# Attention stage: the head-normalising multiply (reciprocal sums times gated values, into hT) moves from the GpSimd queue to the Vector queue

A Trainium2 kernel in raw Bass, reviewed for correctness before it was run.

## The reference

~~~python
import numpy as np
import jax
import jax.numpy as jnp
def _softmax(x, axis=-1):
    return jax.nn.softmax(x, axis=axis)
def _gelu(x):
    return jax.nn.gelu(x, approximate=True)
def _silu(x):
    return jax.nn.silu(x)
def _sigmoid(x):
    return jax.nn.sigmoid(x)
def _layernorm(x, axis=-1, eps=1e-05):
    m = jnp.mean(x, axis=axis, keepdims=True)
    v = jnp.var(x, axis=axis, keepdims=True)
    return (x - m) / jnp.sqrt(v + eps)
def _scatter_add(tgt, idx, src, axis=0):
    return tgt.at[idx].add(src)
def _segment_sum(src, seg, n):
    return jax.ops.segment_sum(src, seg, n)
kernel_name = 'mk_seq_preln_d2_jaxref_r8_7256ff'
def setup_inputs(seed: int=0):
    np.random.seed(seed)
    _w = jnp.asarray
    def _L0_attn_setup():
        import jax, jax.numpy as jnp
        import numpy as np
        HEADS = 16
        DIMS = [64, 64, 64, 64]
        EPS = 0.0001
        P_POW = 2
        def _cdist(Q, K):
            q2 = jnp.sum(Q * Q, axis=-1)
            k2 = jnp.sum(K * K, axis=-1)
            qk = jnp.einsum('hbtd,hbsd->hbts', Q, K)
            d2 = q2[..., :, None] + k2[..., None, :] - 2.0 * qk
            return jnp.sqrt(jnp.maximum(d2, 0.0))
        key = jax.random.key(seed)
        ks = jax.random.split(key, 4)
        b, t, d_in = (2, 256, 128)
        d_proj = HEADS * sum(DIMS)
        X = jax.random.normal(ks[0], (b, t, d_in), dtype=jnp.float32)
        W_in = jax.random.normal(ks[1], (d_in, d_proj), dtype=jnp.float32) * d_in ** (-0.5)
        b_in = jnp.zeros((d_proj,), dtype=jnp.float32)
        W_out = jax.random.normal(ks[2], (HEADS * DIMS[2], d_in), dtype=jnp.float32) * (HEADS * DIMS[2]) ** (-0.5)
        b_out = jnp.zeros((d_in,), dtype=jnp.float32)
        return {'X': X, 'W_in': W_in, 'b_in': b_in, 'W_out': W_out, 'b_out': b_out}
    _L0_attn_in = _L0_attn_setup()
    def _L0_ffn_setup():
        import jax, jax.numpy as jnp
        import numpy as np
        B, S, D = (4, 256, 128)
        EXP = 4
        H = EXP * D
        E = 8
        TOP_K = 2
        key = jax.random.key(seed)
        ks = jax.random.split(key, 8)
        scale1 = 1.0 / np.sqrt(D)
        scale2 = 1.0 / np.sqrt(H)
        x = jax.random.normal(ks[0], (B, S, D), dtype=jnp.float32)
        W1 = jax.random.uniform(ks[1], (E, D, H), jnp.float32, -scale1, scale1)
        b1 = jax.random.uniform(ks[2], (E, H), jnp.float32, -scale1, scale1)
        W2 = jax.random.uniform(ks[3], (E, H, D), jnp.float32, -scale2, scale2)
        b2 = jax.random.uniform(ks[4], (E, D), jnp.float32, -scale2, scale2)
        Wr = jax.random.uniform(ks[5], (D, E), jnp.float32, -scale1, scale1)
        br = jax.random.uniform(ks[6], (E,), jnp.float32, -scale1, scale1)
        return {'input_emb': x, 'W1': W1, 'b1': b1, 'W2': W2, 'b2': b2, 'Wr': Wr, 'br': br}
    _L0_ffn_in = _L0_ffn_setup()
    def _L1_attn_setup():
        import jax, jax.numpy as jnp
        import numpy as np
        EPS = 1e-06
        N_HEADS = 16
        def _heads(t, B, N, H, Dk):
            return t.reshape(B, N, H, Dk).transpose(0, 2, 1, 3)
        key = jax.random.key(seed)
        ks = jax.random.split(key, 5)
        B, N, D = (64, 64, 128)
        x = jax.random.normal(ks[0], (B, N, D), dtype=jnp.float32)
        s = 0.02
        W_q = jax.random.normal(ks[1], (D, D), dtype=jnp.float32) * s
        W_k = jax.random.normal(ks[2], (D, D), dtype=jnp.float32) * s
        W_v = jax.random.normal(ks[3], (D, D), dtype=jnp.float32) * s
        W_o = jax.random.normal(ks[4], (D, D), dtype=jnp.float32) * s
        z = jnp.zeros((D,), dtype=jnp.float32)
        return {'x': x, 'W_q': W_q, 'b_q': z, 'W_k': W_k, 'b_k': z, 'W_v': W_v, 'b_v': z, 'W_o': W_o, 'b_o': z}
    _L1_attn_in = _L1_attn_setup()
    def _L1_ffn_setup():
        import jax, jax.numpy as jnp
        import numpy as np
        CAPACITY_RATIO = 0.75
        key = jax.random.key(seed)
        k1, k2, k3 = jax.random.split(key, 3)
        B, L, D = (4, 1024, 128)
        x = jax.random.normal(k1, (B, L, D), dtype=jnp.float32)
        w_router = jax.random.normal(k2, (D,), dtype=jnp.float32) * 0.02
        w_block = jax.random.normal(k3, (D, D), dtype=jnp.float32) * 0.02
        return {'x': x, 'w_router': w_router, 'w_block': w_block}
    _L1_ffn_in = _L1_ffn_setup()
    _d = {'L0_attn_X': _L0_attn_in['X'], 'L0_attn_W_in': _L0_attn_in['W_in'], 'L0_attn_b_in': _L0_attn_in['b_in'], 'L0_attn_W_out': _L0_attn_in['W_out'], 'L0_attn_b_out': _L0_attn_in['b_out'], 'L0_ffn_W1': _L0_ffn_in['W1'], 'L0_ffn_b1': _L0_ffn_in['b1'], 'L0_ffn_W2': _L0_ffn_in['W2'], 'L0_ffn_b2': _L0_ffn_in['b2'], 'L0_ffn_Wr': _L0_ffn_in['Wr'], 'L0_ffn_br': _L0_ffn_in['br'], 'L1_attn_W_q': _L1_attn_in['W_q'], 'L1_attn_b_q': _L1_attn_in['b_q'], 'L1_attn_W_k': _L1_attn_in['W_k'], 'L1_attn_b_k': _L1_attn_in['b_k'], 'L1_attn_W_v': _L1_attn_in['W_v'], 'L1_attn_b_v': _L1_attn_in['b_v'], 'L1_attn_W_o': _L1_attn_in['W_o'], 'L1_attn_b_o': _L1_attn_in['b_o'], 'L1_ffn_w_router': _L1_ffn_in['w_router'], 'L1_ffn_w_block': _L1_ffn_in['w_block']}
    _x0 = _d['L0_attn_X']
    _d['L0_attn_X'] = jax.random.normal(jax.random.fold_in(jax.random.key(seed), 1), (8, 512, 128), dtype=_x0.dtype)
    del _x0
    return _d
def reference(L0_attn_X, L0_attn_W_in, L0_attn_b_in, L0_attn_W_out, L0_attn_b_out, L0_ffn_W1, L0_ffn_b1, L0_ffn_W2, L0_ffn_b2, L0_ffn_Wr, L0_ffn_br, L1_attn_W_q, L1_attn_b_q, L1_attn_W_k, L1_attn_b_k, L1_attn_W_v, L1_attn_b_v, L1_attn_W_o, L1_attn_b_o, L1_ffn_w_router, L1_ffn_w_block):
    def _L0_attn_ref(X, W_in, b_in, W_out, b_out):
        import jax, jax.numpy as jnp
        import numpy as np
        HEADS = 16
        DIMS = [64, 64, 64, 64]
        EPS = 0.0001
        P_POW = 2
        def _cdist(Q, K):
            q2 = jnp.sum(Q * Q, axis=-1)
            k2 = jnp.sum(K * K, axis=-1)
            qk = jnp.einsum('hbtd,hbsd->hbts', Q, K)
            d2 = q2[..., :, None] + k2[..., None, :] - 2.0 * qk
            return jnp.sqrt(jnp.maximum(d2, 0.0))
        b, t, _ = X.shape
        P = X @ W_in + b_in
        P = P.reshape(b, t, HEADS, sum(DIMS))
        P = jnp.transpose(P, (2, 0, 1, 3))
        splits = np.cumsum(DIMS)[:-1]
        Q, K, V, G = jnp.split(P, splits, axis=-1)
        W = jnp.power(EPS + _cdist(Q, K), -P_POW)
        W = W / (EPS + jnp.sum(W, axis=-1, keepdims=True))
        A = jnp.einsum('hbts,hbse->hbte', W, V)
        H = G * A
        H = jnp.transpose(H, (1, 2, 0, 3)).reshape(b, t, HEADS * DIMS[2])
        return H @ W_out + b_out
    def _L0_ffn_ref(input_emb, W1, b1, W2, b2, Wr, br):
        import jax, jax.numpy as jnp
        import numpy as np
        B, S, D = (4, 256, 128)
        EXP = 4
        H = EXP * D
        E = 8
        TOP_K = 2
        logits = jnp.einsum('bsd,de->bse', input_emb, Wr) + br
        route_w = jax.nn.softmax(logits, axis=-1)
        _, topk_idx = jax.lax.top_k(route_w, TOP_K)
        mask = jax.nn.one_hot(topk_idx, E, dtype=route_w.dtype).sum(-2)
        routed = route_w * mask
        routed = routed / routed.sum(axis=-1, keepdims=True)
        h = jax.nn.relu(jnp.einsum('bsd,edh->ebsh', input_emb, W1) + b1[:, None, None, :])
        expert_out = jnp.einsum('ebsh,ehd->ebsd', h, W2) + b2[:, None, None, :]
        return jnp.einsum('bse,ebsd->bsd', routed, expert_out)
    def _L1_attn_ref(x, W_q, b_q, W_k, b_k, W_v, b_v, W_o, b_o):
        import jax, jax.numpy as jnp
        import numpy as np
        EPS = 1e-06
        N_HEADS = 16
        def _heads(t, B, N, H, Dk):
            return t.reshape(B, N, H, Dk).transpose(0, 2, 1, 3)
        B, N, Dm = x.shape
        H = N_HEADS
        Dk = Dm // H
        q = _heads(x @ W_q.T + b_q, B, N, H, Dk)
        k = _heads(x @ W_k.T + b_k, B, N, H, Dk)
        v = _heads(x @ W_v.T + b_v, B, N, H, Dk)
        dec = jnp.exp(-jnp.arange(N, dtype=jnp.float32) / N)[None, None, :, None]
        qf = jax.nn.relu(q) * dec
        kf = jax.nn.relu(k) * dec
        KV = jnp.einsum('bhnd,bhne->bhde', kf, v)
        Ksum = kf.sum(axis=2)
        denom = jnp.einsum('bhnd,bhd->bhn', qf, Ksum) + EPS
        out = jnp.einsum('bhnd,bhde->bhne', qf, KV) / denom[..., None]
        out = out.transpose(0, 2, 1, 3).reshape(B, N, Dm)
        return out @ W_o.T + b_o
    def _L1_ffn_ref(x, w_router, w_block):
        import jax, jax.numpy as jnp
        import numpy as np
        CAPACITY_RATIO = 0.75
        B, L, D = x.shape
        k = max(1, int(L * CAPACITY_RATIO))
        scores = jnp.einsum('bld,d->bl', x, w_router)
        _, top_idx = jax.lax.top_k(scores, k)
        selected = jnp.take_along_axis(x, top_idx[:, :, None], axis=1)
        processed = jax.nn.gelu(jnp.einsum('bkd,de->bke', selected, w_block))
        batch_idx = jnp.arange(B)[:, None]
        out = x.at[batch_idx, top_idx].set(processed)
        return out
    x = L0_attn_X
    x = x + _L0_attn_ref(_layernorm(x, axis=-1), L0_attn_W_in, L0_attn_b_in, L0_attn_W_out, L0_attn_b_out)
    x = x + _L0_ffn_ref(_layernorm(x, axis=-1), L0_ffn_W1, L0_ffn_b1, L0_ffn_W2, L0_ffn_b2, L0_ffn_Wr, L0_ffn_br)
    x = x + _L1_attn_ref(_layernorm(x, axis=-1), L1_attn_W_q, L1_attn_b_q, L1_attn_W_k, L1_attn_b_k, L1_attn_W_v, L1_attn_b_v, L1_attn_W_o, L1_attn_b_o)
    x = x + _L1_ffn_ref(_layernorm(x, axis=-1), L1_ffn_w_router, L1_ffn_w_block)
    return x
_drawn_inputs = setup_inputs
def setup_inputs(seed=0):
    import zlib
    import numpy as np
    out = dict(_drawn_inputs(seed))
    spreads = {'L0_attn_b_in': (0.0, 0.1),
     'L0_attn_b_out': (0.0, 0.1),
     'L1_attn_b_q': (0.0, 0.482),
     'L1_attn_b_k': (0.0, 0.8),
     'L1_attn_b_v': (0.0, 0.284),
     'L1_attn_b_o': (0.0, 0.1)}
    factors = {'L1_attn_W_q': 3.341}
    for name, (base, spread) in spreads.items():
        noise = np.random.default_rng([zlib.crc32(name.encode()), seed]).standard_normal(out[name].shape)
        drawn = base * np.exp(spread * noise) if base else spread * noise
        out[name] = jnp.asarray(drawn.astype(out[name].dtype))
    for name, factor in factors.items():
        out[name] = (out[name] * factor).astype(out[name].dtype)
    return out
~~~

## The kernel before

This version passed the check below.

Parts that the change does not touch are left out, as marked.

~~~python
from contextlib import ExitStack
import numpy as np
import concourse.bass as bass
from concourse import mybir
ALU = mybir.AluOpType
ACT = mybir.ActivationFunctionType
AX = mybir.AxisListType
F32 = mybir.dt.float32
F32R = mybir.dt.float32r
P = 128
B, T, D = 8, 512, 128
NC = T // P
H0, E0 = 16, 64
PAIRS = H0 // 2
QUADS = H0 // 4
ATT_EPS = 1e-4
LN_EPS = 1e-5
NE, FF = 8, 512
NF = FF // P
TOP_K = 2
H1, E1 = 16, 8
LIN_EPS = 1e-6
KEEP = T * 3 // 4
NQ = B * QUADS
def build(nc, a, out):
    def scratch(name, shape):
        return nc.dram_tensor(name, shape, F32, kind="Internal").ap()
    x1 = scratch("x1", (B, P, NC, D))
    dsum = scratch("head_sums", (QUADS, 4, T))
    drec = scratch("head_recips", (QUADS, 2, 2, T))
    rwd = scratch("routing", (2, NE, T))
    build_attention(nc, a, x1, dsum, drec)
# ... lines 33 to 37 left out
def build_attention(nc, a, x1, dsum, drec):
    with ExitStack() as ctx:
        def sb(name, shape, dt=F32):
            return ctx.enter_context(nc.sbuf_tensor(name, shape, dt))
        def psum(name, shape):
            return ctx.enter_context(nc.psum_tensor(name, shape, F32))
        def sem(name):
            return ctx.enter_context(nc.semaphore(name))
# ... lines 46 to 68 left out
        k2 = sb("k2", [P, 2, 2, NC, 2])
        gT = sb("gT", [P, PAIRS, T])
        hT = sb("hT", [P, PAIRS, T])
        vt = sb("vt", [P, NC, H0 * E0])
        w = sb("w", [P, 2, 4, NC, T])
# ... lines 74 to 106 left out
        s_av = sem("s_av")
        s_gated = sem("s_gated")
        s_srow = sem("s_srow")
        s_sum_out = sem("s_sum_out")
        s_sum_in = sem("s_sum_in")
        s_rec = sem("s_rec")
        s_rec_out = sem("s_rec_out")
        s_bc = sem("s_bc")
        s_hT = sem("s_hT")
        s_xc = sem("s_xc")
        s_x1_out = sem("s_x1_out")
        N_IN = 5
        PERIODS = range(-1, NQ + 3)
        SLOTS = 4
        Q0, K0, G0, Q1, K1, G1 = range(6)
        def bank_uses(j, k):
            names = []
            b, q = divmod(j, QUADS)
            if j + 1 < NQ:
                names += [("p", j + 1, i) for i in (((Q0, K0, G0), (Q1, K1, G1), (), ())[k])]
            if k == 0 and 0 <= j - 2 < NQ:
                names.append(("sum", j - 2))
            if k == 1 and q == 1 and b < B:
                names += [("v", b, n) for n in range(4, 8)]
            if k == 1 and q == 2 and b >= 1:
                names.append(("out", b - 1))
            if k == 2 and j + 1 < NQ:
                names.append(("k2", j + 1))
            if k == 2 and q == 2 and b >= 1:
                names.append(("out_t", b - 1))
            if k == 2 and q == 2 and b + 1 < B:
                names += [("turn", b + 1, h) for h in range(2)]
            if k == 3 and q == 0 and b < B:
                names += [("v", b, n) for n in range(4)]
            return names
        use = {("turn", 0, 0): 0, ("turn", 0, 1): 1}
        for j in PERIODS:
            for k in range(SLOTS):
                for name in bank_uses(j, k):
                    use[name] = len(use)
        def weights_to_split():
            n, first = PAIRS * 3 * P, PAIRS * 3 * P // QUADS
            staged = w[:, 1].rearrange("p u c t -> p (u c t)")
            qkg = [m[:, :, :, :].rearrange("p g i e -> p (g i e)") for m in wqkg]
            return ((staged[:, 0:first], qkg[0][:, 0:first], qkg[1][:, 0:first]),
                    (staged[:, first:n], qkg[0][:, first:], qkg[1][:, first:]),
                    (staged[:, n:n + H0 * E0], wv[0][:, :], wv[1][:, :]))
        block = ctx.enter_context(nc.Block())
        @block.sync
        def _(sp):
            X = a["X"].rearrange("(b c p) d -> b p c d", c=NC, p=P)
            def load_x(tile, b, sem):
                sp.dma_start(tile[:, :, :], X[b]).then_inc(sem, 16)
            load_x(xa, 0, s_xa)
            sp.dma_start(ident[:, :], a["c_ident"]).then_inc(s_ident, 16)
            n = PAIRS * 3 * P
            staged = w[:, 1].rearrange("p u c t -> p (u c t)")
            W = a["W_qkg"].rearrange("p g i e -> p (g i e)")
            sp.dma_start(staged[:, 0:n // QUADS], W[:, 0:n // QUADS]).then_inc(s_w_in, 16)
            sp.dma_start(bqkg[:, :, :], a["b_qkg"]).then_inc(s_in, 16)
            sp.dma_start(nsel[:, :, :], a["c_nsel"]).then_inc(s_in, 16)
            sp.dma_start(bv[:, :], a["b_v"].partition_broadcast(P)).then_inc(s_in, 16)
            sp.dma_start(wout[:, :, :], a["W_out"].rearrange("(g p) d -> p g d", p=P)).then_inc(s_in, 16)
            sp.dma_start(bout[:, :], a["b_out"].rearrange("(p o) -> p o", o=1)).then_inc(s_in, 16)
            sp.dma_start(staged[:, n // QUADS:n], W[:, n // QUADS:]).then_inc(s_rest_in, 16)
            sp.dma_start(staged[:, n:n + H0 * E0], a["W_v"]).then_inc(s_rest_in, 16)
            load_x(xc, 0, s_xc)
            sp.wait_ge(s_xn, NC)
            load_x(xa, 1, s_xa)
            def normalizer(j):
                q = j % QUADS
                sp.wait_ge(s_srow, j + 1)
                sp.dma_start(dsum[q], srow[0:P:32, :]).then_inc(s_sum_out, 16)
                sp.wait_ge(s_sum_out, 16 * (j + 1))
                sp.dma_start(ssum[:, :], dsum[q].rearrange("u t -> (u t)").rearrange("(p k) -> p k", p=P)).then_inc(s_sum_in, 16)
                sp.wait_ge(s_rec, j + 1)
                sp.dma_start(drec[q].rearrange("r v t -> (r v t)").rearrange("(p k) -> p k", p=P), srec[:, :]).then_inc(s_rec_out, 16)
                sp.wait_ge(s_rec_out, 16 * (j + 1))
                for v in range(2):
                    sp.dma_start(hT[64 * v:64 * v + 64, 2 * q:2 * q + 2, :],
                                 drec[q, :, v, :].partition_broadcast(64)).then_inc(s_bc, 16)
            def store_x1(b):
                sp.wait_ge(s_pj_free, use["out_t", b] + 1)
                sp.dma_start(x1[b], xc[:, :, :]).then_inc(s_x1_out, 16)
                sp.wait_ge(s_x1_out, 16 * (b + 1))
            for j in range(NQ):
                normalizer(j)
                b, q = divmod(j, QUADS)
                if q == 0 and b >= 1:
                    store_x1(b - 1)
                    load_x(xc, b, s_xc)
                if q == 1 and b + 2 < B:
                    sp.wait_ge(s_xn, NC * (b + 2))
                    load_x(xa, b + 2, s_xa)
            store_x1(B - 1)
        @block.gpsimd
        def _(pool):
            nc.gpsimd.memset(ones[:, :], 1.0).then_inc(s_ones, 1)
            nc.gpsimd.memset(quarter[:, :].bitcast(F32), 0.25).then_inc(s_ones, 1)
            def squares(j, r):
                g = 2 * j + r
                pool.wait_ge(s_pj_free, use["p", j, 3 * r] + 1)
                if g >= 1:
                    pool.wait_ge(s_sq, 4 * g)
                nc.gpsimd.tensor_tensor(sqq[:, :], query[:, g % 3, :], query[:, g % 3, :], ALU.mult).then_inc(s_sq, 1)
                pool.wait_ge(s_pj_free, use["p", j, 3 * r + 1] + 1)
                if j >= 1:
                    pool.wait_ge(s_pj, use["k2", j - 1] + 1)
                nc.gpsimd.tensor_tensor(sqk[:, r, :], key[:, g % 3, :], key[:, g % 3, :], ALU.mult).then_inc(s_sq, 1)
                pool.wait_ge(s_sq, 4 * g + 1)
                if g >= 3:
                    pool.wait_ge(s_sc, 4 * (g - 2))
                nc.gpsimd.tensor_copy(sqs[0][:, g % 3, :], sqq[:, :]).then_inc(s_sq, 1)
                pool.wait_ge(s_sq, 4 * g + 3)
                nc.gpsimd.tensor_tensor(sqs[1][:, g % 3, :], sqq[:, :], sqs[0][:, g % 3, :].bitcast(F32),
                                        ALU.subtract).then_inc(s_sq, 1)
            def add_chunks(j, u):
                n = 3 * (4 * j + u)
                pool.wait_ge(s_w, 4 * j + u + 1)
                if j >= 1:
                    pool.wait_ge(s_pj, use["sum", j - 1] + 1)
                nc.gpsimd.tensor_tensor(wsum[:, u, :], w[:, j % 2, u, 0, :], w[:, j % 2, u, 1, :], ALU.add).then_inc(s_added, 1)
                for c in (2, 3):
                    pool.wait_ge(s_added, n + c - 1)
                    nc.gpsimd.tensor_tensor(wsum[:, u, :], wsum[:, u, :], w[:, j % 2, u, c, :], ALU.add).then_inc(s_added, 1)
            def normalize(j):
                q = j % QUADS
                pool.wait_ge(s_bc, 32 * (j + 1))
                pool.wait_ge(s_gated, 2 * (j + 1))
                nc.gpsimd.tensor_tensor(hT[:, 2 * q:2 * q + 2, :], hT[:, 2 * q:2 * q + 2, :],
                                        gT[:, 2 * q:2 * q + 2, :], ALU.mult).then_inc(s_hT, 1)
            for j in PERIODS:
                if 0 <= j - 3 < NQ:
                    normalize(j - 3)
                if j + 1 < NQ:
                    squares(j + 1, 0)
                    squares(j + 1, 1)
                if j == -1:
                    for k, (source, hi, lo) in enumerate(weights_to_split()[1:]):
                        pool.wait_ge(s_rest_h, k + 1)
                        nc.gpsimd.tensor_tensor(lo, source, hi.bitcast(F32), ALU.subtract).then_inc(s_rest_l, 1)
                if 0 <= j - 1 < NQ:
                    for u in range(4):
                        add_chunks(j - 1, u)
        @block.tensor
        def _(pe):
            def bank(name):
                n = use[name]
                if n >= 2:
                    pe.wait_ge(s_pj_free, n - 1)
                return n % 2
            def turn(b):
                pe.wait_ge(s_xn, NC * (b + 1))
                for h in range(2):
                    n = bank(("turn", b, h))
                    for c in range(2 * h, 2 * h + 2):
                        m = nc.tensor.transpose(pj[:, n, c % 2 * P:(c % 2 + 1) * P], xn[:, c, :], ident[:, :])
                    m.then_inc(s_pj, 1)
            def values(b, n):
                c, h = divmod(n, 2)
                if n == 0 and b == 0:
                    pe.wait_ge(s_rest_l, 2)
                product(nc, pj[:, bank(("v", b, n)), :], [x[:, c * P:(c + 1) * P] for x in xs],
                        [v[:, h * T:(h + 1) * T] for v in wv]).then_inc(s_pj, 1)
            def projection(j, i):
                b, q = divmod(j, QUADS)
                if q == 0 and i == Q0:
                    pe.wait_ge(s_pj_free, use["turn", b, 1] + 1)
                if j == 1 and i == Q0:
                    pe.wait_ge(s_rest_l, 1)
                product(nc, pj[:, bank(("p", j, i)), :], [m[:, 2 * q + i // 3, i % 3, :] for m in wqkg],
                        [x[:, :] for x in xs]).then_inc(s_pj, 1)
            def key_norms(j):
                n = bank(("k2", j))
                pe.wait_ge(s_sq, 8 * j + 6)
                for r in range(2):
                    for c in range(NC):
                        i = 2 * (NC * r + c)
                        m = nc.tensor.matmul(pj[:, n, i:i + 2], sqk[:, r, c * P:(c + 1) * P], nsel[:, 0, 0:64:32],
                                             start=(i == 0), stop=True, skip_group_check=True)
                m.then_inc(s_pj, 1)
            def distances(j, k):
                g = 2 * j + k // 2
                pe.wait_ge(s_sq, 4 * g + 4)
                if 8 * j + 2 * k >= 2:
                    pe.wait_ge(s_d2, 2 * (8 * j + 2 * k))
                halves = [slice(64 * v, 64 * v + 64) for v in range(2)]
                for i in range(2):
                    for part in range(2):
                        for v in range(2):
                            nc.tensor.matmul(sc[:, i, v, :], quarter[halves[v], :], sqs[part][halves[v], g % 3, :],
                                             start=(part == 0), stop=False)
                for i in range(2):
                    c = 2 * k % NC + i
                    for v in range(2):
                        m = nc.tensor.matmul(sc[:, i, v, :], key[halves[v], g % 3, c * P:(c + 1) * P],
                                             query[halves[v], g % 3, :], start=False, stop=True)
                    m.then_inc(s_sc, 1)
            def weighted_values(j, r):
                g = 2 * (j % QUADS) + r
                pe.wait_ge(s_w, 4 * j + 2 * r + 2)
                if j % QUADS == 0 and r == 0:
                    pe.wait_ge(s_pj_free, use["v", j // QUADS, 7] + 1)
                if j >= 1:
                    pe.wait_ge(s_gated, 2 * (j - 1) + r + 1)
                for c in range(NC):
                    for v in range(2):
                        m = nc.tensor.matmul(av[64 * v:64 * v + 64, r, :], vt[:, c, (2 * g + v) * E0:(2 * g + v + 1) * E0],
                                             w[:, j % 2, 2 * r + v, c, :], start=(c == 0), stop=(c == NC - 1))
                m.then_inc(s_av, 1)
            def sums(j):
                n = bank(("sum", j))
                pe.wait_ge(s_added, 12 * (j + 1))
                for u in range(4):
                    m = nc.tensor.matmul(pj[32 * u:32 * u + 32, n, :], ones[:, :], wsum[:, u, :], start=True, stop=True)
                m.then_inc(s_pj, 1)
            def output(b):
                n = bank(("out", b))
                pe.wait_ge(s_hT, QUADS * (b + 1))
                for g in range(PAIRS):
                    m = nc.tensor.matmul(pj[:, n, :], wout[:, g, :], hT[:, g, :], start=(g == 0), stop=(g == PAIRS - 1))
                m.then_inc(s_pj, 1)
            def turn_output(b):
                n = bank(("out_t", b))
                pe.wait_ge(s_pj_free, use["out", b] + 1)
                for c in range(NC):
                    m = nc.tensor.transpose(pj[:, n, c * P:(c + 1) * P], oT[:, c * P:(c + 1) * P], ident[:, :])
                m.then_inc(s_pj, 1)
            def step(j, k):
                b, q = divmod(j, QUADS)
                if 0 <= j < NQ:
                    distances(j, k)
                if j + 1 < NQ:
                    for i in ((Q0, K0, G0), (Q1, K1, G1), (), ())[k]:
                        projection(j + 1, i)
                if k == 0 and 0 <= j - 2 < NQ:
                    sums(j - 2)
                if k == 1 and q == 1 and b < B:
                    for n in range(4, 8):
                        values(b, n)
                if k == 1 and q == 2 and b >= 1:
                    output(b - 1)
                if k == 2 and 0 <= j - 1 < NQ:
                    weighted_values(j - 1, 0)
                if k == 2 and j + 1 < NQ:
                    key_norms(j + 1)
                if k == 2 and q == 2 and b >= 1:
                    turn_output(b - 1)
                if k == 2 and q == 2 and b + 1 < B:
                    turn(b + 1)
                if k == 3 and 0 <= j - 1 < NQ:
                    weighted_values(j - 1, 1)
                if k == 3 and q == 0 and b < B:
                    for n in range(4):
                        values(b, n)
            pe.wait_ge(s_ident, 16)
            turn(0)
            pe.wait_ge(s_wsplit, 2)
            pe.wait_ge(s_in, 16 * N_IN)
            pe.wait_ge(s_ones, 2)
            for j in PERIODS:
                for k in range(SLOTS):
                    step(j, k)
        @block.vector
        def _(dve):
            def bank(name):
                n = use[name]
                dve.wait_ge(s_pj, n + 1)
                return n % 2
            def norm_stats(b):
                dve.wait_ge(s_xa, 16 * (b + 1))
                layernorm_stats(nc, dve, xa, 0, stats, mv, b, s_stats, s_mv, holder[:, :])
            def norm_apply(b):
                layernorm_apply(nc, dve, xa, 0, xn, mv, std[:, :], rstd[:, :], b, s_std, s_rstd, s_xn)
            def turned(b):
                for h in range(2):
                    n = bank(("turn", b, h))
                    half = slice(h * T // 2, (h + 1) * T // 2)
                    nc.vector.tensor_copy(xs[0][:, half], pj[:, n, 0:T // 2]).then_inc(s_xs, 1)
                    dve.wait_ge(s_xs, 2 * b + h + 1)
                    nc.vector.tensor_tensor(xs[1][:, half], pj[:, n, 0:T // 2], xs[0][:, half].bitcast(F32),
                                            ALU.subtract).then_inc(s_pj_free, 1)
            def values(b, n):
                c, h = divmod(n, 2)
                cols = slice(h * T, (h + 1) * T)
                nc.vector.tensor_tensor(vt[:, c, cols], pj[:, bank(("v", b, n)), :], bv[:, cols], ALU.add).then_inc(s_pj_free, 1)
            def projection(j, i):
                q = j % QUADS
                r, part = divmod(i, 3)
                s = (2 * j + r) % 3
                source, bias = pj[:, bank(("p", j, i)), :], bqkg[:, 2 * q + r, part:part + 1]
                if part == 0:
                    nc.vector.tensor_scalar(query[:, s, :], source, bias, -2.0, ALU.add, ALU.mult).then_inc(s_pj_free, 1)
                elif part == 1:
                    nc.vector.tensor_scalar(key[:, s, :], source, bias, None, ALU.add).then_inc(s_pj_free, 1)
                else:
                    if j >= QUADS:
                        dve.wait_ge(s_hT, j - QUADS + 1)
                    nc.vector.tensor_scalar(gT[:, 2 * q + r, :], source, bias, None, ALU.add).then_inc(s_pj_free, 1)
            def key_norms(j):
                nc.vector.tensor_copy(k2[:, j % 2, :, :, :].rearrange("p r c v -> p (r c v)"),
                                      pj[:, bank(("k2", j)), 0:4 * NC]).then_inc(s_pj_free, 1)
            def distances(j, k):
                s, r = j % 2, k // 2
                if k == 0:
                    dve.wait_ge(s_pj_free, use["k2", j] + 1)
                if j >= 2:
                    dve.wait_ge(s_added, 12 * (j - 2) + 6 * r + 6)
                for i in range(2):
                    c = 2 * k % NC + i
                    dve.wait_ge(s_sc, 8 * j + 2 * k + i + 1)
                    for v in range(2):
                        nc.vector.tensor_scalar(w[:, s, 2 * r + v, c, :], sc[:, i, v, :], k2[:, s, r, c, v:v + 1], 0.0,
                                                ALU.add, ALU.max).then_inc(s_d2, 1)
            def weighted_values(j, r):
                g = 2 * (j % QUADS) + r
                dve.wait_ge(s_av, 2 * j + r + 1)
                dve.wait_ge(s_pj_free, use["p", j, 3 * r + 2] + 1)
                nc.vector.tensor_tensor(gT[:, g, :], av[:, r, :], gT[:, g, :], ALU.mult).then_inc(s_gated, 1)
            def sums(j):
                if j >= 1:
                    dve.wait_ge(s_sum_out, 16 * j)
                nc.vector.tensor_scalar(srow[:, :], pj[:, bank(("sum", j)), :], ATT_EPS, None, ALU.add).then_inc(s_srow, 1)
                dve.wait_ge(s_srow, j + 1)
                nc.vector.memset(holder[:, :], 0.0).then_inc(s_pj_free, 1)
            def reciprocals(j):
                dve.wait_ge(s_sum_in, 16 * (j + 1))
                nc.vector.reciprocal(srec[:, :], ssum[:, :]).then_inc(s_rec, 1)
            def output(b):
                nc.vector.tensor_scalar(oT[:, :], pj[:, bank(("out", b)), :], bout[:, 0:1], None, ALU.add).then_inc(s_pj_free, 1)
            def add_output(b):
                n = bank(("out_t", b))
                dve.wait_ge(s_xc, 16 * (b + 1))
                nc.vector.tensor_tensor(xc[:, :, :], xc[:, :, :], pj[:, n, :].rearrange("p (c d) -> p c d", c=NC),
                                        ALU.add).then_inc(s_pj_free, 1)
            def step(j, k):
                b, q = divmod(j, QUADS)
                if 0 <= j < NQ:
                    distances(j, k)
                if j + 1 < NQ:
                    for i in ((Q0, K0, G0), (Q1, K1, G1), (), ())[k]:
                        projection(j + 1, i)
                if k == 0 and 0 <= j - 2 < NQ:
                    sums(j - 2)
                if k == 0 and q == 2 and b + 1 < B:
                    norm_apply(b + 1)
                if k == 1 and q == 1 and b < B:
                    for n in range(4, 8):
                        values(b, n)
                    if b + 1 < B:
                        norm_stats(b + 1)
                if k == 1 and q == 2 and b >= 1:
                    output(b - 1)
                if k == 2 and 0 <= j - 1 < NQ:
                    weighted_values(j - 1, 0)
                if k == 2 and j + 1 < NQ:
                    key_norms(j + 1)
                if k == 2 and q == 2 and b >= 1:
                    add_output(b - 1)
                if k == 2 and 0 <= j - 2 < NQ:
                    reciprocals(j - 2)
                if k == 2 and q == 2 and b + 1 < B:
                    turned(b + 1)
                if k == 3 and 0 <= j - 1 < NQ:
                    weighted_values(j - 1, 1)
                if k == 3 and q == 0 and b < B:
                    for n in range(4):
                        values(b, n)
            norm_stats(0)
            norm_apply(0)
            turned(0)
            source, hi, lo = weights_to_split()[0]
            dve.wait_ge(s_w_in, 16)
            nc.vector.tensor_copy(hi, source).then_inc(s_wsplit, 1)
            dve.wait_ge(s_wsplit, 1)
            nc.vector.tensor_tensor(lo, source, hi.bitcast(F32), ALU.subtract).then_inc(s_wsplit, 1)
            dve.wait_ge(s_in, 16 * N_IN)
            for j in PERIODS:
                for k in range(SLOTS):
                    step(j, k)
        @block.scalar
        def _(act):
            def weights(j):
                b, q = divmod(j, QUADS)
                slot = j % 2
                for u in range(4):
                    r, v = divmod(u, 2)
                    act.wait_ge(s_d2, 16 * j + 2 * (4 * r + 3) + v + 1)
                    nc.scalar.activation(w[:, slot, u, :, :], w[:, slot, u, :, :], ACT.Sqrt).then_inc(s_sqrt, 1)
                def ln(u):
                    act.wait_ge(s_sqrt, j * 4 + u + 1)
                    nc.scalar.activation(w[:, slot, u, :, :], w[:, slot, u, :, :], ACT.Ln, bias=ATT_EPS).then_inc(s_ln, 1)
                if q == 1 and b + 1 < B:
                    root(nc, act, std[:, :], mv, b + 1, s_mv, s_std)
                nc.scalar.preload_act_table_set("natural_log_exp_and_others")
                ln(0)
                for u in range(4):
                    if u < 3:
                        ln(u + 1)
                    act.wait_ge(s_ln, j * 4 + u + 1)
                    nc.scalar.activation(w[:, slot, u, :, :], w[:, slot, u, :, :], ACT.Exp, scale=-2.0).then_inc(s_w, 1)
            root(nc, act, std[:, :], mv, 0, s_mv, s_std)
            act.wait_ge(s_rest_in, 32)
            for source, hi, lo in weights_to_split()[1:]:
                nc.scalar.copy(hi, source).then_inc(s_rest_h, 1)
            for j in range(NQ):
                weights(j)
def layernorm_stats(nc, dve, x, b, stats, mv, n, s_stats, s_mv, holder):
    nc.vector.memset(holder, 0.0)
    for c in range(NC):
        nc.vector.bn_stats(stats[:, c, :], chunk(x, b, c)).then_inc(s_stats, 1)
    dve.wait_ge(s_stats, NC * (n + 1))
    nc.vector.memset(holder, 0.0)
    for c in range(NC):
        nc.vector.bn_aggr(mv[:, c, :], stats[:, c, :]).then_inc(s_mv, 1)
def layernorm_apply(nc, dve, x, b, xn, mv, std, rstd, n, s_std, s_rstd, s_xn):
    dve.wait_ge(s_std, n + 1)
    nc.vector.reciprocal(rstd, std).then_inc(s_rstd, 1)
    dve.wait_ge(s_rstd, n + 1)
    for c in range(NC):
        nc.vector.tensor_scalar(xn[:, c, :], chunk(x, b, c), mv[:, c, 0:1], rstd[:, c:c + 1],
                                ALU.subtract, ALU.mult).then_inc(s_xn, 1)
def root(nc, act, std, mv, n, s_mv, s_std):
    act.wait_ge(s_mv, NC * (n + 1))
    nc.scalar.activation(std, mv[:, :, 1], ACT.Sqrt, bias=LN_EPS).then_inc(s_std, 1)
def chunk(x, b, c):
    return x[:, bass.ds(b * NC + c, 1), :].rearrange("p o d -> p (o d)")
def build_rest(nc, a, x1, rwd, out):
    with ExitStack() as ctx:
        def sb(name, shape, dt=F32):
            return ctx.enter_context(nc.sbuf_tensor(name, shape, dt))
        def psum(name, shape):
            return ctx.enter_context(nc.psum_tensor(name, shape, F32))
        x = sb("x", [P, B * NC, D])
        ident = sb("ident", [P, P])
        w1 = sb("w1", [P, NE, FF])
        w1s = [sb("w1_h", [P, NE, FF], F32R), sb("w1_l", [P, NE, FF], F32R)]
        w2 = sb("w2", [P, NE * NF, D])
        w2s = [sb("w2_h", [P, NE * NF, D], F32R), sb("w2_l", [P, NE * NF, D], F32R)]
        b1 = sb("b1", [P, NE * NF])
        b2 = sb("b2", [P, NE])
        wr = sb("wr", [P, NE])
        br = sb("br", [P, NE])
        wq = sb("wq", [P, D])
        bq = sb("bq", [P, 1])
# ... lines 552 to 611 left out
        S = {n: ctx.enter_context(nc.semaphore("s_" + n)) for n in names}
        in_w1 = [ctx.enter_context(nc.semaphore(f"s_in_w1_{e}")) for e in range(NE)]
        in_w2 = [ctx.enter_context(nc.semaphore(f"s_in_w2_{e}")) for e in range(NE)]
        NU = NE * NF
        AHEAD = 6
# ... lines 617 to 627 left out
        N_F = 13
        N_T = 13
# ... lines 630 to 639 left out
        def _(sp):
# ... lines 641 to 668 left out
            sp.wait_ge(S["out_dma"], 16 * B)
        @block.gpsimd
        def _(pool):
            nc.gpsimd.memset(kv[:, :, 2 * D:2 * D + 1], 1.0).then_inc(S["ones2"], 1)
            def split_w2(e):
                experts = slice(e * NF, (e + 1) * NF)
                pool.wait_ge(in_w2[e], 16)
                nc.gpsimd.tensor_copy(w2s[0][:, experts, :], w2[:, experts, :]).then_inc(S["w2s"], 1)
                pool.wait_ge(S["w2s"], 2 * e + 1)
                nc.gpsimd.tensor_tensor(w2s[1][:, experts, :], w2[:, experts, :], w2s[0][:, experts, :].bitcast(F32),
                                        ALU.subtract).then_inc(S["w2s"], 1)
            def low_part(j):
                pool.wait_ge(S["hrh"], j + 1)
                nc.gpsimd.tensor_tensor(hrs[1][:, j % 3, :, :], hr[:, j % 2, :, :], hrs[0][:, j % 3, :, :].bitcast(F32),
                                        ALU.subtract).then_inc(S["hrl"], 1)
            split_w2(0)
# ... lines 685 to 773 left out
        def _(pe):
# ... lines 775 to 909 left out
            for b in range(B + 2):
                if b == 1:
                    pe.wait_ge(S["in_tail"], 16 * len(tail_loads))
                for k in range(NU):
                    step(b, k)
        @block.vector
        def _(dve):
            V = nc.vector
# ... lines 918 to 936 left out
            def softmax_end(f):
                dve.wait_ge(S["exp"], f + 1)
                lf(f, V.tensor_reduce(m4[:, :], pr[:, :, :], AX.X, ALU.add))
                lf(f, V.reciprocal(i4[:, :], m4[:, :]))
                lf(f, V.tensor_tensor(pr[:, :, :], pr[:, :, :], over(i4, NE), ALU.mult))
            def expert_ranks(f):
                pj_ = pr[:, :, :].unsqueeze(2).to_broadcast([P, NC, NE, NE])
                pe_ = over(pr, NE)
                V.tensor_tensor(gt[:, :, :, :], pj_, pe_, ALU.is_gt)
                lf(f, V.tensor_tensor(eq[:, :, :, :], pj_, pe_, ALU.is_equal))
                lf(f, V.tensor_tensor(eq[:, :, :, :], eq[:, :, :, :], every(etri, NC), ALU.mult))
                lf(f, V.tensor_tensor(gt[:, :, :, :], gt[:, :, :, :], eq[:, :, :, :], ALU.add))
            def routing(f):
                lf(f, V.tensor_reduce(rank[:, :, :], gt[:, :, :, :], AX.X, ALU.add))
                lf(f, V.scalar_tensor_tensor(rw[:, :, :], rank[:, :, :], float(TOP_K), pr[:, :, :], ALU.is_lt, ALU.mult))
                lf(f, V.tensor_reduce(m4[:, :], rw[:, :, :], AX.X, ALU.add))
                lf(f, V.reciprocal(i4[:, :], m4[:, :]))
                V.tensor_tensor(rw[:, :, :], rw[:, :, :], over(i4, NE), ALU.mult).then_inc(S["rw"], 1)
            def hand_over(f):
                dve.wait_ge(S["xT_f"], f + 1)
# ... lines 957 to 972 left out
            def decayed_keys(t):
                V.scalar_tensor_tensor(kv[:, :, 0:D], kv[:, :, 0:D], 0.0, over(dec, D), ALU.max, ALU.mult).then_inc(S["kv"], 1)
            def mask_heads(t):
                dve.wait_ge(S["kvm_ps"], t + 1)
                V.tensor_tensor(kvm[:, 0:D], ta[:, 0:D], hmask[:, 0:D], ALU.mult)
                V.tensor_scalar(kvm[:, D:D + H1], hmask[:, D:D + H1], ta[:, D:D + 1], None, ALU.mult).then_inc(S["kvm"], 1)
            nd = tb[:, :, :].rearrange("p g (c d) -> p (g c) d", c=2)
            def denominators(t):
                dve.wait_ge(S["nd_ps"], t + 1)
                lt(t, V.tensor_tensor(den[:, :, :], nd[:, :, D:D + H1], over(dec, H1), ALU.mult))
                lt(t, V.tensor_scalar(den[:, :, :], den[:, :, :], LIN_EPS, None, ALU.add))
                lt(t, V.reciprocal(rden[:, :, :], den[:, :, :]))
                lt(t, V.tensor_tensor(rden[:, :, :], rden[:, :, :], over(dec, H1), ALU.mult))
            def divide(t):
                V.tensor_tensor(o1[:, :, :].rearrange("p c (h e) -> p c h e", e=E1),
                                nd[:, :, 0:D].rearrange("p c (h e) -> p c h e", e=E1), over(rden, E1), ALU.mult).then_inc(S["o1"], 1)
            def add_linear(t):
                xc = x[:, t * NC:(t + 1) * NC, :]
# ... lines 991 to 995 left out
            def token_scores(t):
                dve.wait_ge(S["xn_t"], NC * (2 * t + 2))
                lt(t, V.tensor_tensor(prod[:, :, :], xn_t[:, :, :], every(wrt, NC), ALU.mult))
                V.tensor_reduce(score[:, :], prod[:, :, :], AX.X, ALU.add).then_inc(S["score_col"], 1)
            def token_ranks(t, c):
                dve.wait_ge(S["score_ps"], t + 1)
                V.tensor_scalar(scr[:, 0, c, :], tb[:, 1, :], score[:, c:c + 1], None, ALU.is_gt, ALU.add, accum_out=above[:, 0, c:c + 1])
                ins = V.scalar_tensor_tensor(scr[:, 1, c, :], tb[:, 1, :], score[:, c:c + 1],
                                             ttri[:, (NC - 1 - c) * P:(2 * NC - 1 - c) * P], ALU.is_equal, ALU.mult,
                                             accum_out=above[:, 1, c:c + 1])
                if c == NC - 1:
# ... lines 1007 to 1011 left out
            def result_others(t):
                for c in range(NC):
                    ins = V.scalar_tensor_tensor(res[:, c, :], xn_t[:, c, :], keep[:, 1, c:c + 1], chunk(x, t, c), ALU.mult, ALU.add)
                lt(t, ins)
            def result_kept(t):
                dve.wait_ge(S["gel"], t + 1)
                for c in range(NC):
                    ins = V.scalar_tensor_tensor(res[:, c, :], gel[:, c, :], keep[:, 0, c:c + 1], res[:, c, :], ALU.mult, ALU.add)
                ins.then_inc(S["res"], 1)
            def split_w1(e):
# ... lines 1022 to 1025 left out
            def weigh(g):
# ... lines 1027 to 1034 left out
                V.scalar_tensor_tensor(yT[:, :] if e == 0 else ye[:, :], y[:, g % 2, :], b2[:, e:e + 1],
                                       rb[b % 2][:, e, :], ALU.add, ALU.mult).then_inc(S["ye"], 1)
            def add_weighed(g):
                b, e = g // NE, g % NE
# ... lines 1039 to 1127 left out
def kernel(**inputs):
# ... lines 1129 to 1151 left out
    a = {k: nc.dram_tensor(f"in_{k}", v.shape, F32, kind="ExternalInput").ap() for k, v in arrays.items()}
    out = nc.dram_tensor("out", (B, T, D), F32, kind="ExternalOutput").ap()
# ... lines 1154 to 1157 left out
~~~

## The change

The multiply that turns the broadcast reciprocals in `hT` into normalised gated heads is taken off GpSimd, which already carries the squares and the chunk sums. It becomes part of the Vector schedule, at slot 0 of period j for quad j - 3, right after `sums(j - 2)`. The operands, the waits on `s_bc` and `s_gated` and the increment of `s_hT` stay the same. The output projection on TensorE should therefore see the same contract, with the two-input elementwise work on the faster engine.

~~~diff
--- before.py
+++ after.py
@@ -228,17 +228,9 @@
                 nc.gpsimd.tensor_tensor(wsum[:, u, :], w[:, j % 2, u, 0, :], w[:, j % 2, u, 1, :], ALU.add).then_inc(s_added, 1)
                 for c in (2, 3):
                     pool.wait_ge(s_added, n + c - 1)
                     nc.gpsimd.tensor_tensor(wsum[:, u, :], wsum[:, u, :], w[:, j % 2, u, c, :], ALU.add).then_inc(s_added, 1)
-            def normalize(j):
-                q = j % QUADS
-                pool.wait_ge(s_bc, 32 * (j + 1))
-                pool.wait_ge(s_gated, 2 * (j + 1))
-                nc.gpsimd.tensor_tensor(hT[:, 2 * q:2 * q + 2, :], hT[:, 2 * q:2 * q + 2, :],
-                                        gT[:, 2 * q:2 * q + 2, :], ALU.mult).then_inc(s_hT, 1)
             for j in PERIODS:
-                if 0 <= j - 3 < NQ:
-                    normalize(j - 3)
                 if j + 1 < NQ:
                     squares(j + 1, 0)
                     squares(j + 1, 1)
                 if j == -1:
@@ -431,8 +423,14 @@
                 nc.vector.memset(holder[:, :], 0.0).then_inc(s_pj_free, 1)
             def reciprocals(j):
                 dve.wait_ge(s_sum_in, 16 * (j + 1))
                 nc.vector.reciprocal(srec[:, :], ssum[:, :]).then_inc(s_rec, 1)
+            def normalize(j):
+                q = j % QUADS
+                dve.wait_ge(s_bc, 32 * (j + 1))
+                dve.wait_ge(s_gated, 2 * (j + 1))
+                nc.vector.tensor_tensor(hT[:, 2 * q:2 * q + 2, :], hT[:, 2 * q:2 * q + 2, :],
+                                        gT[:, 2 * q:2 * q + 2, :], ALU.mult).then_inc(s_hT, 1)
             def output(b):
                 nc.vector.tensor_scalar(oT[:, :], pj[:, bank(("out", b)), :], bout[:, 0:1], None, ALU.add).then_inc(s_pj_free, 1)
             def add_output(b):
                 n = bank(("out_t", b))
@@ -447,8 +445,10 @@
                     for i in ((Q0, K0, G0), (Q1, K1, G1), (), ())[k]:
                         projection(j + 1, i)
                 if k == 0 and 0 <= j - 2 < NQ:
                     sums(j - 2)
+                if k == 0 and 0 <= j - 3 < NQ:
+                    normalize(j - 3)
                 if k == 0 and q == 2 and b + 1 < B:
                     norm_apply(b + 1)
                 if k == 1 and q == 1 and b < B:
                     for n in range(4, 8):
~~~

## The check

The check is the build for the chip, then a run in the instruction-level simulator with its race detector on. The run must end, and the outputs must be finite and agree with the reference within bounds. The ways it can end:

A. it passes
B. a data race: two accesses to the same memory (SBUF, PSUM or DRAM) that nothing orders, a PSUM bank conflict among them
C. a semaphore race: a wait that different increments can meet, or an increment or clear that is not ordered with a wait and can change what the wait sees
D. deadlock or hang: instructions wait on each other for ever, whether the build finds the cycle, the simulator stops, or the run times out
E. NaN or inf turns up in an output or on the way
F. wrong values: finite, but they differ from the reference by more than the check allows
G. a read of memory that was never written or still holds another tile's data, or an access out of bounds
H. the build refuses the kernel: no space, an operand or instruction that the hardware rules do not allow, or a check of the builder such as low-precision accumulation
I. the chip stops the program with an error

## The review, before the run

**Order on the Vector queue (least trusted place).** `s_hT` has one producer, `normalize`, which now runs on Vector. It has two waiters. PE waits in `output` (`pe.wait_ge(s_hT, QUADS * (b + 1))`). Vector waits in the G branch of `projection` (`dve.wait_ge(s_hT, j - QUADS + 1)`), which protects `gT` from being overwritten while `normalize` still reads it. Before the change that second wait crossed engines; now producer and waiter share one in-order queue.

In `step(j, 0)` Vector runs these in order:
- `distances(j, 0)`
- `projection(j + 1, Q0)`, `projection(j + 1, K0)`, `projection(j + 1, G0)`
- `sums(j - 2)`
- `normalize(j - 3)`

`projection(j + 1, G0)` has `part == 2`, so for j + 1 >= 4 it waits for `s_hT >= (j + 1) - 4 + 1 = j - 2`. The value j - 2 is reached only by `normalize(j - 3)`, since normalize(0) makes it 1, normalize(1) makes it 2, and so on.

With numbers:
- Periods -1 to 2 project quads 0 to 3, `j >= QUADS` is false, and no wait is emitted.
- In period 3, slot 0, `projection(4, G0)` waits for `s_hT >= 1`.
- At that point `s_hT` is 0. The first increment belongs to `normalize(0)`, guarded by `0 <= j - 3`, which sits after `sums(1)` in the same slot.
- Vector therefore waits for an instruction behind it in its own queue. No other engine increments `s_hT`.

In the old version GpSimd ran `normalize(0)` at the head of period 3, independent of Vector's position, so the wait was met.

**What the rest does then.** SP finishes `normalizer(0)`, because `s_rec` came from slot 2 of period 2. It then stops at `s_srow >= 2`, since `sums(1)` is behind the blocked wait. ScalarE stops in `weights(3)`: it needs `s_d2 >= 55` and only 52 have been posted. PE stops on `s_pj_free` for a bank Vector has not released. GpSimd stops in `squares(4, 1)`, waiting for the evacuation of Q1. Nothing can break the cycle.

**Inputs of the moved multiply.** `s_bc` counts two DMAs of 16 per quad, so 32 * (j + 1) is the full count. The wait on `s_gated` at 2 * (j + 1) covers both `weighted_values` writes of `gT`, a same-engine read-after-write guard. Both are in order.

**Reuse of `hT`.** The broadcast for quad 4b follows `reciprocals(4b)`. That is issued after `add_output(b - 1)` in period 4b + 2, slot 2, after PE has read `hT` in `output(b - 1)`. This is safe and unchanged.

**SP order.** `store_x1(b - 1)` waits for `out_t` in period 4b + 2, and the reload of `xa` waits for `norm_apply` in slot 0 of an earlier period than the `normalize` that depends on it. Neither adds a cycle.

**PE `output(b - 1)`.** It sits in slot 1 of period 4b + 2 and needs normalize(4b - 1) from slot 0 of that period. The placement would fit if Vector reached it.

**GpSimd.** Removing `normalize` leaves `squares` and `add_chunks` with their own waits on `s_sq`, `s_w` and `s_added`. None relied on the removed instruction.

**Operands and numerics.** The operands are two fp32 SBUF inputs on all 128 partitions, both starting at partition 0. The in-place output matches the first input exactly, and the multiply is the same. No space, PSUM or dtype rule is touched.

**Races.** Up to period 3 the instructions that run are those of the passing version. Their ordering does not depend on the removed GpSimd multiply, so a race report ahead of the stall is unlikely.

Chances: A 2%, B 1%, C 1%, D 94%, E 0%, F 1%, G 0%, H 1%, I 0%.

Forecast: D.

## The result

The version deadlocked.

~~~text
DeadlockException: Deadlock detected!
simulate(): machine quiescent with 36 timeline(s) still parked — deadlock:
  core 0 I-2443: parked on DeviceAcquire { device: Engine { engine: PE, component: WAIT_STAGE }, role: OTHER, parts: DeviceParts { mask: 65535, mode: 0 } }
  core 0 I-2443: parked on SemWait { wait: SyncWait { sync_type: semaphore, id: 116, ant_name: Some("s_pj_free"), wait_mode: sem_ge_imm, wait_value: Some(44), wait_reg: None }, receive_overhead_ns: 29 }
  core 0 I-2444: parked on DeviceAcquire { device: Engine { engine: PE, component: WAIT_STAGE }, role: OTHER, parts: DeviceParts { mask: 65535, mode: 0 } }
  core 0 I-2445: parked on DeviceAcquire { device: Engine { engine: PE, component: WAIT_STAGE }, role: OTHER, parts: DeviceParts { mask: 65535, mode: 0 } }
  core 0 I-2447: parked on DeviceAcquire { device: Engine { engine: PE, component: WAIT_STAGE }, role: OTHER, parts: DeviceParts { mask: 65535, mode: 0 } }
  core 0 I-2448: parked on DeviceAcquire { device: Engine { engine: PE, component: WAIT_STAGE }, role: OTHER, parts: DeviceParts { mask: 65535, mode: 0 } }
  core 0 I-2449: parked on DeviceAcquire { device: Engine { engine: PE, component: WAIT_STAGE }, role: OTHER, parts: DeviceParts { mask: 65535, mode: 0 } }
  core 0 I-2451: parked on DeviceAcquire { device: Engine { engine: PE, component: WAIT_STAGE }, role: OTHER, parts: DeviceParts { mask: 65535, mode: 0 } }
  core 0 I-2452: parked on DeviceAcquire { device: Engine { engine: PE, component: WAIT_STAGE }, role: OTHER, parts: DeviceParts { mask: 65535, mode: 0 } }
  core 0 I-550: parked on SemWait { wait: SyncWait { sync_type: semaphore, id: 116, ant_name: Some("s_pj_free"), wait_mode: sem_ge_imm, wait_value: Some(46), wait_reg: None }, receive_overhead_ns: 8 }
  core 0 I-6409: parked on SemWait { wait: SyncWait { sync_type: semaphore, id: 132, ant_name: Some("s_hT"), wait_mode: sem_ge_imm, wait_value: Some(1), wait_reg: None }, receive_overhead_ns: 7 }
  core 0 I-6411: parked on DeviceAcquire { device: Engine { engine: DVE, component: WAIT_STAGE }, role: OTHER, parts: DeviceParts { mask: 65535, mode: 0 } }
  core 0 I-75: parked on SemWait { wait: SyncWait { sync_type: semaphore, id: 126, ant_name: Some("s_srow"), wait_mode: sem_ge_imm, wait_value: Some(2), wait_reg: None }, receive_overhead_ns: 0 }
  core 0 I-8576: parked on SemWait { wait: SyncWait { sync_type: semaphore, id: 119, ant_name: Some("s_d2"), wait_mode: sem_ge_imm, wait_value: Some(55), wait_reg: None }, receive_overhead_ns: 8 }
[cut]
~~~

## The repair

A later version passed the same check. Against the failing version:

~~~diff
--- before.py
+++ after.py
@@ -435,25 +435,25 @@
             def add_output(b):
                 n = bank(("out_t", b))
                 dve.wait_ge(s_xc, 16 * (b + 1))
                 nc.vector.tensor_tensor(xc[:, :, :], xc[:, :, :], pj[:, n, :].rearrange("p (c d) -> p c d", c=NC),
                                         ALU.add).then_inc(s_pj_free, 1)
             def step(j, k):
                 b, q = divmod(j, QUADS)
                 if 0 <= j < NQ:
                     distances(j, k)
+                if k == 0 and 0 <= j - 3 < NQ:
+                    normalize(j - 3)
                 if j + 1 < NQ:
                     for i in ((Q0, K0, G0), (Q1, K1, G1), (), ())[k]:
                         projection(j + 1, i)
                 if k == 0 and 0 <= j - 2 < NQ:
                     sums(j - 2)
-                if k == 0 and 0 <= j - 3 < NQ:
-                    normalize(j - 3)
                 if k == 0 and q == 2 and b + 1 < B:
                     norm_apply(b + 1)
                 if k == 1 and q == 1 and b < B:
                     for n in range(4, 8):
                         values(b, n)
                     if b + 1 < B:
                         norm_stats(b + 1)
                 if k == 1 and q == 2 and b >= 1:
                     output(b - 1)
~~~

## Which parts matter

Each of these was run through the same check:

- only the part of the repair at lines 444 to 444 (from `if j + 1 < NQ:`) of the failing version: failed with a data race ("RaceCondition: Single-core race (core 0) / READ(hT) without proper synchronization with prior op WRITE(hT) which is DVE instruction #1182, but this READ is only synchronized with DVE instructions through #1181. / Prior Instruction I-8554 : DVE TensorTensor wait:S[s_gated]>=60 out=[dt.float32@hT_set+1024:[[4096, 128], [1, 1024]]] in=[dt.float32@hT_set+1024:[[4096, 128], [1, 1024]], dt.float32@gT_set+1024:[[4096, 128], [1, 1024]]] op=AluOpType.mult  update:S[s_hT]++1")
- only the part of the repair at lines 449 to 450 (from `if k == 0 and 0 <= j - 3 < NQ:`) of the failing version: deadlocked, as before

## Why

**Fault.** In the Vector program, `step(j, 0)` of the failing version puts these in order:
- `distances(j, 0)`
- the projections `Q0`, `K0`, `G0` of quad j + 1
- `sums(j - 2)`
- `normalize(j - 3)`

The waiter comes first. For `part == 2` and `j >= QUADS`, `projection` emits `dve.wait_ge(s_hT, j - QUADS + 1)`. Called for quad j + 1, it needs `s_hT >= j - 2`. The holder comes later in the same queue: `normalize(j - 3)` is the increment that raises `s_hT` to j - 2, and after the change nothing else increments it.

Periods -1 to 2 project quads 0 to 3 and emit no wait on `s_hT`. In period 3, `projection(4, G0)` needs `s_hT >= 1`. The semaphore is 0, because `normalize(0)` stands behind that wait. In the old version GpSimd supplied the increment from its own queue.

**The message.** Every value printed agrees with this stop.
- Vector is parked on `s_hT` at 1. Only quad 4's G branches use that value, and `G0` is first.
- Counting `use` gives Q0, K0, G0 of quad 4 the numbers 41, 42, 43, then ("sum", 1) 44, then Q1 45. Vector has released K0, so `s_pj_free` is 43.
- PE wants the bank for Q1, which is use 45, so it waits for 44.
- GpSimd in `squares(4, 1)` waits for 45 + 1 = 46.
- SP in `normalizer(1)` waits for `s_srow` 2, which `sums(1)` would give. That call also stands behind the blocked wait.
- ScalarE in `weights(3)` waits for `s_d2` 48 + 6 + 0 + 1 = 55, with 48 + 4 = 52 posted.

**Repair.** Calling `normalize(j - 3)` after `distances` and before the projections puts the producer ahead of its waiter. In period 3 its own waits can be met by earlier work. `s_gated >= 2` comes from `weighted_values(0, ·)` in period 1. `s_bc >= 32` follows `sums(0)` and `reciprocals(0)` in period 2. The same holds for each later period: `normalize(j - 3)` makes `s_hT` j - 2, exactly what `projection(j + 1, G0)` asks. This is a cure, not a silenced check.

The runs of parts split the roles.
- Removing only the late call deadlocks as before: Vector then has no `normalize` at all.
- Inserting only the early call gets past the deadlock, but leaves two calls per quad, and the run ends in a data race on `hT`.

The removal is therefore needed as well, to keep one increment and one multiply per quad.

The race of that partial version can be counted out. The named writer waits for `s_gated>=60`, so it is `normalize(29)`, and +1024 is its quad's offset in `hT`. With doubled increments, `s_hT` reaches 32 at the second `normalize(15)`, so `output(7)`'s wait on 32 no longer covers quads 28 to 31. Its only other relevant Vector wait, `s_pj_free` for bank ("out", 7), covers the evacuation of ("sum", 30), whose `memset` comes just before the second `normalize(29)`. That matches #1181 against #1182.

**Not settled.** The printed race text does not name the reader; `output(7)` is inferred from the counts. The second multiply by `gT` would also give wrong values, but no run reached a comparison (not run).

## On a chip

The hang would occur on a chip too: the tensor-engine page of the Trainium skill says VectorE's queue is strict FIFO, so a wait whose only increment stands behind it in that queue can never be met, and the execution would time out. This rests on that page and on the code order; no chip run is shown.

## The review in hindsight

The review was right, and one step decided it. It noticed that `s_hT` has a waiter on Vector as well as on PE, then wrote out the order inside slot 0 and put a number on the first trip: "In period 3, slot 0, `projection(4, G0)` waits for `s_hT >= 1`", with `normalize(0)` behind it.

Its predicted stops for the other engines agree with the tool: `s_srow` at 2, `s_d2` at 55, PE on `s_pj_free`, GpSimd on the evacuation of Q1. It also separated the input waits (`s_bc`, `s_gated`), which were sound, from the position of the call, which was not. The run shows no flaw in it.

## What to carry to other kernels

When an instruction moves to another engine, list every waiter on the semaphore it increments and see whether one now shares its queue. If so, and no other queue supplies the count, the increment that brings the semaphore to the awaited value must come before the wait in that queue's code order; check the first trip on which the wait is emitted, with numbers. Waits that were sound across two engines can become a self-wait with no change to any count. When moving such a call, also delete the old one: the run with both copies got past the deadlock and then failed with a data race, which the counts trace to doubled increments meeting a consumer's wait early.
